# Residual add moved from an accumulating Pool DMA to VectorE, a single-buffered `part`, and a new row split, in a Winograd pre-activation convolution

A Trainium2 kernel in raw Bass, reviewed for correctness before it was run.

## The reference

~~~python
import numpy as np
import jax
import jax.numpy as jnp
def _softmax(x, axis=-1):
    return jax.nn.softmax(x, axis=axis)
def _gelu(x):
    return jax.nn.gelu(x, approximate=True)
def _silu(x):
    return jax.nn.silu(x)
def _sigmoid(x):
    return jax.nn.sigmoid(x)
def _layernorm(x, axis=-1, eps=1e-5):
    m = jnp.mean(x, axis=axis, keepdims=True)
    v = jnp.var(x, axis=axis, keepdims=True)
    return (x - m) / jnp.sqrt(v + eps)
def _scatter_add(tgt, idx, src, axis=0):
    return tgt.at[idx].add(src)
def _segment_sum(src, seg, n):
    return jax.ops.segment_sum(src, seg, n)
kernel_name = 'mk_conv_preact_d1_conv_nchw192_834165'
def setup_inputs(seed: int = 0):
    np.random.seed(seed)
    _w = jnp.asarray
    def _rec_inputs():
        import jax
        import jax.numpy as jnp
        _gk = jax.random.key(seed)
        x = -0.000357 + 1 * jax.random.normal(jax.random.fold_in(_gk, 1), (32, 192, 56, 56), jnp.float32)
        return x
    x = _rec_inputs()
    def _L0_conv_setup():
        import jax, jax.numpy as jnp
        import numpy as np
        B, CIN, H, W = (32, 192, 56, 56)
        COUT, K, PAD, STRIDE = (192, 3, 1, 1)
        key = jax.random.key(seed)
        k1, k2 = jax.random.split(key, 2)
        x = jax.random.normal(k1, (B, CIN, H, W), dtype=jnp.float32)
        weight = jax.random.normal(k2, (COUT, CIN * K * K), dtype=jnp.float32) * 0.02
        bias = jnp.zeros((COUT,), dtype=jnp.float32)
        return {'x': x, 'weight': weight, 'bias': bias}
    _L0_conv_all = _L0_conv_setup()
    _L0_conv_in = {k: v for k, v in _L0_conv_all.items() if k in ('weight', 'bias', )}
    del _L0_conv_all
    return {
        "x": x,
        "L0_conv_weight": _L0_conv_in["weight"],
        "L0_conv_bias": _L0_conv_in["bias"],
    }
def reference(x, L0_conv_weight, L0_conv_bias):
    import jax
    import jax.numpy as jnp
    def _L0_conv_ref(x, weight, bias):
        import jax, jax.numpy as jnp
        import numpy as np
        B, CIN, H, W = (32, 192, 56, 56)
        COUT, K, PAD, STRIDE = (192, 3, 1, 1)
        xp = jnp.pad(x, ((0, 0), (0, 0), (PAD, PAD), (PAD, PAD)))
        Bn, C, Hp, Wp = xp.shape
        Ho = (Hp - K) // STRIDE + 1
        Wo = (Wp - K) // STRIDE + 1
        patches = jnp.stack([xp[:, :, i:i + Ho * STRIDE:STRIDE, j:j + Wo * STRIDE:STRIDE] for i in range(K) for j in range(K)], axis=2)
        cols = patches.reshape(Bn, C * K * K, Ho * Wo)
        out = jnp.einsum('bkl,ok->bol', cols, weight) + bias[None, :, None]
        return out.reshape(Bn, COUT, Ho, Wo)
    def _gn(v, G=32, eps=1e-5):
        B_, C_, H_, W_ = v.shape
        g = v.reshape(B_, G, C_ // G, H_, W_)
        m = jnp.mean(g, axis=(2, 3, 4), keepdims=True)
        s = jnp.var(g, axis=(2, 3, 4), keepdims=True)
        return ((g - m) / jnp.sqrt(s + eps)).reshape(v.shape)
    def _ln_c(v, eps=1e-6):
        m = jnp.mean(v, axis=1, keepdims=True)
        s = jnp.var(v, axis=1, keepdims=True)
        return (v - m) / jnp.sqrt(s + eps)
    def _ln_t(v, eps=1e-5):
        m = jnp.mean(v, axis=-1, keepdims=True)
        s = jnp.var(v, axis=-1, keepdims=True)
        return (v - m) / jnp.sqrt(s + eps)
    def _to_tokens(v):
        B_, C_, H_, W_ = v.shape
        return v.reshape(B_, C_, H_ * W_).transpose(0, 2, 1)
    def _from_tokens(t, like):
        B_, C_, H_, W_ = like.shape
        return t.transpose(0, 2, 1).reshape(B_, C_, H_, W_)
    x = x + _L0_conv_ref(_gn(x), L0_conv_weight, L0_conv_bias)
    return x
_drawn_inputs = setup_inputs
def setup_inputs(seed=0):
    import zlib
    import numpy as np
    out = dict(_drawn_inputs(seed))
    spreads = {'L0_conv_bias': (0.0, 0.1)}
    factors = {}
    for name, (base, spread) in spreads.items():
        noise = np.random.default_rng([zlib.crc32(name.encode()), seed]).standard_normal(out[name].shape)
        drawn = base * np.exp(spread * noise) if base else spread * noise
        out[name] = jnp.asarray(drawn.astype(out[name].dtype))
    for name, factor in factors.items():
        out[name] = (out[name] * factor).astype(out[name].dtype)
    return out
~~~

## The kernel before

This version passed the check below.

~~~python
from contextlib import ExitStack
import numpy as np
import concourse.bass as bass
from concourse import mybir
F32 = mybir.dt.float32
F16 = mybir.dt.float16
BF16 = mybir.dt.bfloat16
I32 = mybir.dt.int32
ALU = mybir.AluOpType
ACT = mybir.ActivationFunctionType
AX = mybir.AxisListType
P = 128
IMAGES, CH, H, W = 32, 192, 56, 56
REST = CH - P
GROUPS, EPS = 32, 1e-5
PER_GROUP = CH // GROUPS
KX = 3
TAPS = 3 * KX
PAIRS = IMAGES // 2
OUT = 4
POINTS = OUT + 2
TILES = (4, 4, 3, 3)
STEPS = len(TILES)
FIRST_ROW = [OUT * sum(TILES[:j]) for j in range(STEPS)]
MAXT = max(TILES)
WP = W + 2
assert OUT * sum(TILES) == H
SLOT = {1: 0, 3: 1, 2: 2, 4: 3, 0: 4, 5: 5}
BANKS = POINTS // 2
A, B, R = 0, 1, 2
V_SCALE = 32.0
U_SCALE = 2.0 ** 14
LEAST = 2.0 ** -100
EXPONENT = 0x7F800000
PROLOGUE = [(R, 0), (A, 0), (B, 0), (R, 1)]
LEAD = len(PROLOGUE)
def group_matrices():
    a = np.arange(P) // PER_GROUP
    r = (P + np.arange(P) % REST) // PER_GROUP
    image = np.arange(P) // REST
    aa = a[:, None] == a[None]
    ra = r[:, None] == a[None]
    ar = a[:, None] == r[None]
    rr = (r[:, None] == r[None]) & (image[:, None] == image[None])
    mats = [aa, ra & (image[:, None] == 0), ra & (image[:, None] == 1),
            ar & (image[None] == 0), ar & (image[None] == 1), rr]
    return (np.stack(mats, axis=1) / PER_GROUP).astype(np.float32)
AA, RA0, RA1, AR0, AR1, RR = range(6)
def preact_conv(nc, x, w_rows, w_cols, bias, matrices, identity, out):
    with ExitStack() as ctx:
        def sb(name, shape, dt=F32):
            return ctx.enter_context(nc.sbuf_tensor(name, shape, dt))
        def sem(name):
            return ctx.enter_context(nc.semaphore(name))
        xt = sb("xt", [P, 2, 3, H, W])
        norm = sb("norm", [P, 2, OUT * MAXT + 2, W])
        diff = sb("diff", [P, MAXT, OUT, W])
        quad = sb("quad", [P, MAXT, 2, W])
        v = sb("v", [P, MAXT, POINTS, W])
        va = sb("va", [P, 2, 2, 2, MAXT, POINTS, WP], F16)
        vr = sb("vr", [P, 2, MAXT, POINTS, WP], F16)
        st = sb("st", [P, 2, 2, 2, MAXT, POINTS, WP], F16)
        m13 = sb("m13", [P, 2, 2 * MAXT * W])
        sums = sb("sums", [P, 2, 2 * MAXT * W])
        difs = sb("difs", [P, 2, 2 * MAXT * W])
        part = sb("part", [P, 2, MAXT, OUT, W])
        ua = sb("ua", [P, 2, POINTS, KX, CH], F16)
        ur = sb("ur", [P, POINTS, KX, CH], F16)
        ul = sb("ul", [P, POINTS, CH], F16)
        us = sb("us", [P, POINTS, CH], F16)
        mats = sb("mats", [P, 6, P])
        ident = sb("ident", [P, P])
        ones = sb("ones", [P, P])
        biases = sb("biases", [P, 2])
        unscale = sb("unscale", [P, 2])
        minus = sb("minus", [P, 2])
        scales = sb("scales", [P, 6, 2])
        diag = sb("diag", [P, 2, P])
        row_scale = sb("row_scale", [P, CH])
        unread = sb("unread", [P, H * W], BF16)
        total = sb("total", [P, 3])
        neg_mean = sb("neg_mean", [P, 3])
        squares = sb("squares", [P, 3])
        ch_mean = sb("ch_mean", [P, 3])
        ch_var = sb("ch_var", [P, 3])
        mean = sb("mean", [P, 3])
        dev = sb("dev", [P, 3])
        spread = sb("spread", [P, 3])
        ve = sb("ve", [P, 3])
        sd = sb("sd", [P, 3])
        r0 = sb("r0", [P, 3])
        r1 = sb("r1", [P, 3])
        rstd = sb("rstd", [P, 2, 3])
        shift = sb("shift", [P, 2, 3])
        flat = xt[:, 1, :, :, :].rearrange("p u h w -> p (u h w)")
        WIDE = TAPS * CH
        wr = [flat[:, i * WIDE:(i + 1) * WIDE] for i in (0, 1)]
        wc = [flat[:, i * WIDE:(i + 1) * WIDE].rearrange("p (i k o) -> p i k o", i=3, k=KX)
              for i in (2, 3)]
        FU = POINTS * KX * CH
        assert FU == 2 * WIDE
        u = flat[:, 0:FU].rearrange("p (s k o) -> p s k o", s=POINTS, k=KX)
        low_rest = flat[:, 4 * WIDE:4 * WIDE + FU // 2].bitcast(F16)\
            .rearrange("p (s k o) -> p s k o", s=POINTS, k=KX)
        ps = ctx.enter_context(nc.psum_tensor("ps", [P, 8, 512], F32))
        STAT = 2 * BANKS
        x_loaded = [[sem(f"x_loaded{p}{t}") for t in range(3)] for p in range(2)]
        rows_loaded = sem("rows_loaded")
        cols_loaded = sem("cols_loaded")
        const_loaded = sem("const_loaded")
        cleared = sem("cleared")
        set_dve = sem("set_dve")
        diag_ready = sem("diag_ready")
        spread_out = sem("spread_out")
        weights_ready = sem("weights_ready")
        summed = sem("summed")
        moments_in = sem("moments_in")
        moments_out = sem("moments_out")
        var_ready = sem("var_ready")
        sd_ready = sem("sd_ready")
        stat_dve = sem("stat_dve")
        rstd_ready = sem("rstd_ready")
        sp_passed = sem("sp_passed")
        edged = sem("edged")
        normed = sem("normed")
        diffed = sem("diffed")
        v_ready = sem("v_ready")
        high_ready = sem("high_ready")
        low_ready = [sem(f"low_ready{t}") for t in range(3)]
        stacked = [sem("stacked0"), sem("stacked1")]
        products = sem("products")
        m13_ready = sem("m13_ready")
        halves = sem("halves")
        combined = sem("combined")
        finished = sem("finished")
        added = sem("added")
        in_place = sem("in_place")
        pool_passed = sem("pool_passed")
        y_stored = [sem("y_stored0"), sem("y_stored1")]
        STACK_INC = 8 * 16
        UNIT_INC = [16, 16, 32]
        PAIR_STORED = STEPS * sum(UNIT_INC)
        FREE = 2
        CREDIT = 16
        def outside(j):
            return (j == 0) + (j == STEPS - 1)
        def edges_before(j, t):
            order = [(R, 0), (A, 0), (B, 0), (R, 1), (A, 1), (B, 1), (R, 2), (A, 2), (B, 2), (R, 3), (A, 3), (B, 3)]
            return sum(outside(jj) for _, jj in order[:order.index((t, j)) + 1])
        block = ctx.enter_context(nc.Block())
        @block.sync
        def _(sp):
            def load(first, par):
                for t in (A, B):
                    sp.dma_start(xt[:, par, t], x[bass.ds(first + t, 1), 0:P].rearrange("n c h w -> (n c) h w"))\
                      .then_inc(x_loaded[par][t], 16)
                for i in (0, 1):
                    sp.dma_start(xt[i * REST:(i + 1) * REST, par, R],
                                 x[bass.ds(first + i, 1), P:CH].rearrange("n c h w -> (n c) h w"))\
                      .then_inc(x_loaded[par][R], 16)
            def store(first, par, t, j):
                rows = slice(FIRST_ROW[j], FIRST_ROW[j] + OUT * TILES[j])
                if t != R:
                    sp.dma_start(out[bass.ds(first + t, 1), 0:P, rows].rearrange("n c h w -> (n c) h w"),
                                 xt[:, par, t, rows]).then_inc(y_stored[par], 16)
                else:
                    for i in (0, 1):
                        sp.dma_start(out[bass.ds(first + i, 1), P:CH, rows].rearrange("n c h w -> (n c) h w"),
                                     xt[i * REST:(i + 1) * REST, par, t, rows]).then_inc(y_stored[par], 16)
            def stack(j, sp_):
                n = TILES[j] * POINTS * WP
                for i in (0, 1):
                    mine = slice(i * REST, (i + 1) * REST)
                    high = vr[mine, 0].rearrange("p t s c -> p (t s c)")
                    low = vr[mine, 1].rearrange("p t s c -> p (t s c)")
                    s1 = st[:, sp_, i, 0].rearrange("p t s c -> p (t s c)")
                    s2 = st[:, sp_, i, 1].rearrange("p t s c -> p (t s c)")
                    sp.dma_start(s1[0:REST, 0:n], high[:, 0:n]).then_inc(stacked[sp_], 16)
                    sp.dma_start(s1[REST:P, 0:n], low[:, 0:n]).then_inc(stacked[sp_], 16)
                    sp.dma_start(s2[0:REST, 0:n], high[:, 0:n]).then_inc(stacked[sp_], 16)
                    sp.dma_start(s2[REST:P, 0:n - 1], high[:, 1:n]).then_inc(stacked[sp_], 16)
            sp.dma_start(wr[0], w_rows[0:P]).then_inc(rows_loaded, 16)
            for i in (0, 1):
                sp.dma_start(wr[1][i * REST:(i + 1) * REST], w_rows[P:CH]).then_inc(rows_loaded, 16)
            sp.dma_start(mats[:], matrices).then_inc(const_loaded, 16)
            sp.dma_start(ident[:], identity).then_inc(const_loaded, 16)
            sp.dma_start(biases[:, 0:1], bias[0:P]).then_inc(const_loaded, 16)
            for i in (0, 1):
                sp.dma_start(biases[i * REST:(i + 1) * REST, 1:2], bias[P:CH]).then_inc(const_loaded, 16)
            load(0, 0)
            sp.dma_start(wc[0], w_cols[0:P]).then_inc(cols_loaded, 16)
            for i in (0, 1):
                sp.dma_start(wc[1][i * REST:(i + 1) * REST], w_cols[P:CH]).then_inc(cols_loaded, 16)
            for par in (0, 1):
                sp.sem_inc(y_stored[par], CREDIT)
            for k in (0, 1):
                sp.wait_ge(low_ready[R], k + 1)
                stack(k, k % 2)
            sp.wait_ge(weights_ready, 1)
            def body(m, last=False):
                for par in (0, 1):
                    final = last and par == 1
                    first = 4 * m + 2 * par
                    if not final:
                        sp.wait_ge(y_stored[1 - par], PAIR_STORED * (m + par) + CREDIT)
                        sp.sem_inc(sp_passed, 1)
                        load(first + 2, 1 - par)
                    for j in range(STEPS):
                        k = 8 * m + 4 * par + j
                        for t in (A, B, R):
                            sp.wait_ge(in_place, 3 * k + t + 1 + FREE)
                            sp.sem_inc(sp_passed, 1)
                            store(first, par, t, j)
                        if not (final and j >= 2):
                            sp.wait_ge(low_ready[R], k + 3)
                            sp.sem_inc(sp_passed, 1)
                            sp.wait_ge(products, 3 * BANKS * (k + 1))
                            stack((j + 2) % STEPS, j % 2)
            with sp.Fori(0, PAIRS // 2 - 1) as m:
                body(m)
            body(PAIRS // 2 - 1, last=True)
            for par in (0, 1):
                sp.wait_ge(y_stored[par], PAIR_STORED * PAIRS // 2 + CREDIT)
        @block.tensor
        def _(pe):
            def average(rnd):
                src = (ch_mean, spread)[rnd]
                terms = [(A, [(AA, A), (RA0, R)]), (B, [(AA, B), (RA1, R)]), (R, [(AR0, A), (AR1, B), (RR, R)])]
                for t, parts in terms:
                    for i, (mat, s) in enumerate(parts):
                        mm = nc.tensor.matmul(ps[:, STAT + rnd, t:t + 1], mats[:, mat], src[:, s:s + 1],
                                              start=(i == 0), stop=(i == len(parts) - 1))
                mm.then_inc(moments_out, 1)
            def bank_of_products(b, g_par, t, j):
                n, kp = TILES[j], j % 2
                images = (t,) if t != R else (0, 1)
                couts = slice(0, P) if t != R else slice(P, CH)
                for s in (2 * b, 2 * b + 1):
                    at_cols = slice((s % 2) * n * W, (s % 2 + 1) * n * W)
                    def parts(i, part, kx):
                        return va[:, kp, i, part, 0:n, s, kx:kx + W]
                    def stacks(i, which, kx):
                        return st[:, kp, i, which, 0:n, s, kx:kx + W]
                    terms = []
                    for kx in range(KX):
                        terms += [(ua[:, 0, s, kx, couts], parts, 0, kx),
                                  (ua[:, 1, s, kx, couts], parts, 0, kx),
                                  (ua[:, 0, s, kx, couts], parts, 1, kx)]
                    terms += [(ur[:, s, kx, couts], stacks, 0, kx) for kx in range(KX)]
                    terms += [(ul[:, s, couts], stacks, 0, KX - 1), (us[:, s, couts], stacks, 1, 0)]
                    for i_term, (lhs, tile_of, which, kx) in enumerate(terms):
                        for i in images:
                            at = slice(0, P) if t != R else slice(i * REST, (i + 1) * REST)
                            mm = nc.tensor.matmul(ps[at, BANKS * g_par + b, at_cols], lhs, tile_of(i, which, kx),
                                                  start=(i_term == 0), stop=(i_term == len(terms) - 1))
                mm.then_inc(products, 1)
            pe.wait_ge(const_loaded, 80)
            pe.wait_ge(cleared, 1)
            pe.wait_ge(diag_ready, 1)
            nc.tensor.matmul(ps[:, 0, 0:P], ones[:], diag[:, 0], start=True, stop=True)
            nc.tensor.matmul(ps[:, 1, 0:REST], ones[0:REST], diag[0:REST, 1, 0:REST], start=True, stop=True)\
              .then_inc(spread_out, 1)
            for rnd in (0, 1):
                pe.wait_ge(moments_in, rnd + 1)
                average(rnd)
            pe.wait_ge(weights_ready, 1)
            def body(n, last=False):
                for j in range(STEPS):
                    k = STEPS * n + j
                    for t in (A, B, R):
                        g_par = (j + t) % 2
                        if t != R:
                            pe.wait_ge(low_ready[t], k + 1)
                        if t == A:
                            pe.wait_ge(stacked[j % 2], STACK_INC * (2 * n + j // 2 + 1))
                        for b in range(BANKS):
                            rnd = {(2, B, 0): 0, (2, R, 0): 1}.get((j, t, b))
                            if rnd is not None and not last:
                                pe.wait_ge(moments_in, 2 * n + 3 + rnd)
                                average(rnd)
                            pe.wait_ge((m13_ready, halves, finished)[b], 3 * k + t + 1)
                            bank_of_products(b, g_par, t, j)
            with pe.Fori(0, PAIRS - 1) as n:
                body(n)
            body(PAIRS - 1, last=True)
        @block.scalar
        def _(act):
            SUM_STEPS = 7
            def x_flat(par, t):
                return xt[:, par, t].rearrange("p h w -> p (h w)")
            def sum_x(p, par, t, m):
                act.wait_ge(x_loaded[par][t], UNIT_INC[t] * (m + 1))
                if not (isinstance(p, int) and p == 0 and t == A):
                    act.wait_ge(summed, SUM_STEPS * p + t)
                nc.scalar.activation(unread[:], x_flat(par, t), ACT.Copy, accum_out=total[:, t:t + 1])\
                  .then_inc(summed, 1)
            def negate_means(p):
                act.wait_ge(summed, SUM_STEPS * p + 3)
                nc.scalar.mul(neg_mean[:], total[:], -1.0 / (H * W)).then_inc(summed, 1)
            def sum_squares(p, par, t):
                act.wait_ge(summed, SUM_STEPS * p + 4 + t)
                nc.scalar.activation(unread[:], x_flat(par, t), ACT.Square, bias=neg_mean[:, t:t + 1],
                                     accum_out=squares[:, t:t + 1]).then_inc(summed, 1)
            def deviation(p):
                act.wait_ge(var_ready, p + 1)
                nc.scalar.activation(sd[:], ve[:], ACT.Sqrt).then_inc(sd_ready, 1)
            def normalise(q_par, t, par, j):
                first, n = FIRST_ROW[j] - 1, OUT * TILES[j] + 2
                top, bottom = max(first, 0), min(first + n, H)
                nc.scalar.activation(norm[:, q_par, top - first:bottom - first], xt[:, par, t, top:bottom],
                                     ACT.Identity, bias=shift[:, par, t:t + 1], scale=rstd[:, par, t:t + 1])\
                  .then_inc(normed, 1)
            def high(q, t, j):
                n = TILES[j]
                act.wait_ge(v_ready, q + 1)
                to = va[:, j % 2, t, 0, 0:n] if t != R else vr[:, 0, 0:n]
                nc.scalar.copy(to[:, :, :, 1:1 + W].rearrange("p t s c -> p (t s) c"),
                               v[:, 0:n].rearrange("p t s c -> p (t s) c")).then_inc(high_ready, 1)
            for t in (A, B, R):
                sum_x(0, 0, t, 0)
            negate_means(0)
            for t in (A, B, R):
                sum_squares(0, 0, t)
            deviation(0)
            act.wait_ge(cleared, 3)
            act.wait_ge(const_loaded, 80)
            act.wait_ge(rstd_ready, 1)
            normalise(0, R, 0, 0)
            following = PROLOGUE[1:] + [(A, 1)]
            for q, (t, k) in enumerate(PROLOGUE):
                if q:
                    act.wait_ge(v_ready, q)
                nt, nk = following[q]
                normalise((q + 1) % 2, nt, 0, nk)
                if (t, k) == (R, 1):
                    act.wait_ge(stacked[0], STACK_INC)
                high(q, t, k)
            def m1_m3(k, j, t):
                n, g_par, c = TILES[j] * W, (j + t) % 2, t // 2
                act.wait_ge(products, BANKS * (3 * k + t) + 1)
                act.wait_ge(halves, 3 * k + t + 1)
                bank = ps[:, BANKS * g_par]
                nc.scalar.activation(m13[:, g_par, 0:n], bank[:, 0:n], ACT.Identity,
                                     bias=biases[:, c:c + 1], scale=unscale[:, c:c + 1])
                nc.scalar.mul(m13[:, g_par, n:2 * n], bank[:, n:2 * n], unscale[:, c:c + 1])\
                  .then_inc(m13_ready, 1)
            act.wait_ge(weights_ready, 1)
            m1_m3(0, 0, A)
            def body(m, last=False):
                for par in (0, 1):
                    final = last and par == 1
                    p, p_par = 2 * m + par + 1, 1 - par
                    for j in range(STEPS):
                        k = 8 * m + 4 * par + j
                        for t in (A, B, R):
                            if (j, t) == (2, B) and not final:
                                deviation(p)
                            ahead = {A: 1, B: 1, R: 2}[t]
                            if not (final and j + ahead >= STEPS):
                                if t == R:
                                    act.wait_ge(stacked[(j + 1) % 2],
                                                STACK_INC * (4 * m + 2 * par + (j + 1) // 2 + 1))
                                high(LEAD + 3 * k + t, t, (j + ahead) % STEPS)
                            if t != R:
                                m1_m3(k, j, t + 1)
                            elif not (final and j == STEPS - 1):
                                m1_m3(k + 1, (j + 1) % STEPS, A)
                            nt, nj = (t + 1) % 3, j + {A: 1, B: 2, R: 2}[t]
                            if (j, t) == (2, B) and not final:
                                act.wait_ge(rstd_ready, p + 1)
                            if not (final and nj >= STEPS):
                                normalise((LEAD + j + t + 1) % 2, nt, (par + nj // STEPS) % 2, nj % STEPS)
                            if final:
                                continue
                            if (j, t) == (0, B):
                                sum_x(p, p_par, A, m + par)
                            if (j, t) == (0, R):
                                sum_x(p, p_par, B, m + par)
                                sum_x(p, p_par, R, m + par)
                            if (j, t) == (1, A):
                                negate_means(p)
                                sum_squares(p, p_par, A)
                            if (j, t) == (1, B):
                                sum_squares(p, p_par, B)
                                sum_squares(p, p_par, R)
            with act.Fori(0, PAIRS // 2 - 1) as m:
                body(m)
            body(PAIRS // 2 - 1, last=True)
        @block.gpsimd
        def _(pool):
            def body(m):
                for par in (0, 1):
                    for j in range(STEPS):
                        n, rows = TILES[j], slice(FIRST_ROW[j], FIRST_ROW[j] + OUT * TILES[j])
                        for t in (A, B, R):
                            k = 8 * m + 4 * par + j
                            pool.wait_ge(finished, 3 * k + t + 1 + FREE)
                            pool.sem_inc(pool_passed, 1)
                            pool.dma_start(xt[:, par, t, rows].rearrange("p h c -> p (h c)"),
                                           part[:, (j + t) % 2, 0:n].rearrange("p t i c -> p (t i c)"),
                                           accum_op=ALU.add).then_inc(added, 16)
                            pool.wait_ge(added, 16 * (3 * k + t + 1))
                            pool.sem_inc(in_place, 1)
            with pool.Fori(0, PAIRS // 2) as m:
                body(m)
        @block.vector
        def _(dve):
            setup_steps = [0]
            def link(ins):
                setup_steps[0] += 1
                ins.then_inc(set_dve, 1)
                dve.wait_ge(set_dve, setup_steps[0])
            CHAIN = 13
            def link_stat(ins, p, i):
                ins.then_inc(stat_dve, 1)
                dve.wait_ge(stat_dve, CHAIN * p + i)
            def channel_moments(p):
                dve.wait_ge(summed, 7 * p + 7)
                link_stat(nc.vector.tensor_scalar(ch_mean[:], neg_mean[:], -1.0, None, ALU.mult), p, 1)
                link_stat(nc.vector.tensor_scalar(ch_var[:], squares[:], 1.0 / (H * W), None, ALU.mult), p, 2)
                dve.sem_inc(moments_in, 1)
            def group_mean(p):
                dve.wait_ge(moments_out, 2 * p + 1)
                link_stat(nc.vector.tensor_copy(mean[:], ps[:, STAT, 0:3]), p, 3)
                link_stat(nc.vector.tensor_tensor(dev[:], ch_mean[:], mean[:], ALU.subtract), p, 4)
                link_stat(nc.vector.tensor_tensor(dev[:], dev[:], dev[:], ALU.mult), p, 5)
                link_stat(nc.vector.tensor_tensor(spread[:], dev[:], ch_var[:], ALU.add), p, 6)
                dve.sem_inc(moments_in, 1)
            def group_var(p):
                dve.wait_ge(moments_out, 2 * p + 2)
                link_stat(nc.vector.tensor_scalar(ve[:], ps[:, STAT + 1, 0:3], EPS, None, ALU.add), p, 7)
                dve.sem_inc(var_ready, 1)
            def group_rstd(p, par):
                dve.wait_ge(sd_ready, p + 1)
                link_stat(nc.vector.reciprocal(r0[:], sd[:]), p, 8)
                link_stat(nc.vector.tensor_tensor(r1[:], ve[:], r0[:], ALU.mult), p, 9)
                link_stat(nc.vector.scalar_tensor_tensor(r1[:], r1[:], -0.5, r0[:], ALU.mult, ALU.mult), p, 10)
                link_stat(nc.vector.tensor_scalar(r1[:], r1[:], V_SCALE, 1.5 * V_SCALE, ALU.mult, ALU.add), p, 11)
                link_stat(nc.vector.tensor_tensor(rstd[:, par], r0[:], r1[:], ALU.mult), p, 12)
                link_stat(nc.vector.scalar_tensor_tensor(shift[:, par], mean[:], -1.0, rstd[:, par],
                                                         ALU.mult, ALU.mult), p, 13)
                dve.sem_inc(rstd_ready, 1)
            def set_edges(q_par, j):
                if j == 0:
                    nc.vector.memset(norm[:, q_par, 0], 0.0).then_inc(edged, 1)
                if j == STEPS - 1:
                    nc.vector.memset(norm[:, q_par, OUT * TILES[j] + 1], 0.0).then_inc(edged, 1)
            def differences(q, q_par, j, p, t):
                n = TILES[j]
                dve.wait_ge(normed, q + 1)
                if outside(j):
                    dve.wait_ge(edged, 6 * p + edges_before(j, t))
                g = norm[:, q_par]
                nc.vector.tensor_tensor(diff[:, 0:n].rearrange("p t i c -> p (t i c)"),
                                        g[:, 2:OUT * n + 2].rearrange("p h c -> p (h c)"),
                                        g[:, 0:OUT * n].rearrange("p h c -> p (h c)"), ALU.subtract)
                d12 = g[:, 1:1 + OUT * n].rearrange("p (t i) c -> p t (i c)", i=OUT)[:, :, 0:2 * W]
                d34 = g[:, 1:1 + OUT * n].rearrange("p (t i) c -> p t (i c)", i=OUT)[:, :, 2 * W:4 * W]
                nc.vector.scalar_tensor_tensor(quad[:, 0:n].rearrange("p t i c -> p t (i c)"), d12, -4.0, d34,
                                               ALU.mult, ALU.add).then_inc(diffed, 1)
            def transform(q, j):
                n = TILES[j]
                dve.wait_ge(diffed, q + 1)
                d01 = diff[:, 0:n, 0:2].rearrange("p t i c -> p t (i c)")
                d23 = diff[:, 0:n, 2:4].rearrange("p t i c -> p t (i c)")
                nc.vector.scalar_tensor_tensor(v[:, 0:n, 4:6].rearrange("p t i c -> p t (i c)"), d01, -4.0, d23,
                                               ALU.mult, ALU.add)
                for i, f in ((3, 2.0), (4, -2.0)):
                    nc.vector.scalar_tensor_tensor(v[:, 0:n, SLOT[i]], diff[:, 0:n, 1], f, diff[:, 0:n, 2],
                                                   ALU.mult, ALU.add)
                nc.vector.tensor_tensor(v[:, 0:n, SLOT[1]], quad[:, 0:n, 1], quad[:, 0:n, 0], ALU.add)
                nc.vector.tensor_tensor(v[:, 0:n, SLOT[2]], quad[:, 0:n, 1], quad[:, 0:n, 0], ALU.subtract)\
                  .then_inc(v_ready, 1)
            def low(q, t, j):
                n = TILES[j]
                dve.wait_ge(high_ready, q + 1)
                src = va[:, j % 2, t] if t != R else vr
                view = lambda part_: src[:, part_, 0:n, :, 1:1 + W].rearrange("p t s c -> p (t s) c")
                nc.vector.tensor_tensor(view(1), v[:, 0:n].rearrange("p t s c -> p (t s) c"), view(0),
                                        ALU.subtract).then_inc(low_ready[t], 1)
            def form_halves(k, t, g_par, j):
                n, c = 2 * TILES[j] * W, t // 2
                dve.wait_ge(m13_ready, 3 * k + t + 1 + FREE)
                dve.wait_ge(products, 3 * BANKS * k + BANKS * t + 2)
                m24 = ps[:, BANKS * g_par + 1, 0:n]
                nc.vector.scalar_tensor_tensor(sums[:, g_par, 0:n], m24, unscale[:, c:c + 1], m13[:, g_par, 0:n],
                                               ALU.mult, ALU.add)
                nc.vector.scalar_tensor_tensor(difs[:, g_par, 0:n], m24, minus[:, c:c + 1], m13[:, g_par, 0:n],
                                               ALU.mult, ALU.add).then_inc(halves, 1)
            def combine(k, t, g_par, j, rows):
                n = TILES[j]
                if rows[0] == 0:
                    dve.wait_ge(halves, 3 * k + t + 1 + FREE)
                for row in rows:
                    src, f = (sums, difs)[row % 2], 2.0 ** row
                    one, two = (src[:, g_par, i * n * W:(i + 1) * n * W].rearrange("p (t c) -> p t c", c=W)
                                for i in (0, 1))
                    ins = nc.vector.scalar_tensor_tensor(part[:, g_par, 0:n, row], two, f, one, ALU.mult, ALU.add)
                if rows[-1] == OUT - 1:
                    ins.then_inc(combined, 1)
            def finish(k, t, g_par, j):
                n, c = TILES[j], t // 2
                dve.wait_ge(combined, 3 * k + t + 1)
                dve.wait_ge(products, 3 * BANKS * k + BANKS * t + 3)
                for i, row in ((0, 0), (1, 3)):
                    m = ps[:, BANKS * g_par + 2, i * n * W:(i + 1) * n * W].rearrange("p (t c) -> p t c", c=W)
                    y = part[:, g_par, 0:n, row]
                    ins = nc.vector.scalar_tensor_tensor(y, m, unscale[:, c:c + 1], y, ALU.mult, ALU.add)
                ins.then_inc(finished, 1)
            nc.vector.memset(ones[:], 1.0).then_inc(cleared, 1)
            for tile_ in (va[:].rearrange("p a b c t s w -> p (a b c t s) w"),
                          vr[:].rearrange("p c t s w -> p (c t s) w")):
                nc.vector.memset(tile_[:, :, 0:WP:WP - 1], 0.0).then_inc(cleared, 1)
            for free in (m13_ready, halves, finished, in_place):
                dve.sem_inc(free, FREE)
            dve.wait_ge(rows_loaded, 48)
            for c in (0, 1):
                nc.vector.tensor_reduce(scales[:, 0, c:c + 1], wr[c], AX.X, ALU.max).then_inc(set_dve, 1)
                nc.vector.tensor_reduce(scales[:, 1, c:c + 1], wr[c], AX.X, ALU.min).then_inc(set_dve, 1)
            setup_steps[0] = 4
            dve.wait_ge(set_dve, 4)
            link(nc.vector.scalar_tensor_tensor(scales[:, 2], scales[:, 1], -1.0, scales[:, 0],
                                                ALU.mult, ALU.max))
            link(nc.vector.tensor_scalar(scales[:, 3], scales[:, 2], LEAST, None, ALU.max))
            link(nc.vector.tensor_scalar(scales[:, 4].bitcast(I32), scales[:, 3].bitcast(I32), EXPONENT, None,
                                         ALU.bitwise_and))
            link(nc.vector.tensor_scalar(unscale[:], scales[:, 4], 1.0 / (U_SCALE * V_SCALE), None, ALU.mult))
            link(nc.vector.tensor_scalar(minus[:], unscale[:], -1.0, None, ALU.mult))
            link(nc.vector.reciprocal(scales[:, 5], unscale[:]))
            dve.wait_ge(const_loaded, 80)
            for c in (0, 1):
                link(nc.vector.tensor_scalar(diag[:, c], ident[:], scales[:, 5, c:c + 1], 1.0 / V_SCALE,
                                             ALU.mult, ALU.mult))
            dve.sem_inc(diag_ready, 1)
            dve.wait_ge(spread_out, 1)
            link(nc.vector.tensor_copy(row_scale[:, 0:P], ps[:, 0, 0:P]))
            link(nc.vector.tensor_copy(row_scale[:, P:CH], ps[:, 1, 0:REST]))
            dve.wait_ge(cols_loaded, 48)
            def weights(c):
                g = wc[c]
                for i in range(3):
                    for kx in range(KX):
                        ins = nc.vector.tensor_tensor(g[:, i, kx], g[:, i, kx], row_scale[:], ALU.mult)
                link(ins)
                g0, g1, g2 = (g[:, i].rearrange("p k o -> p (k o)") for i in range(3))
                to = {i: u[:, SLOT[i]].rearrange("p k o -> p (k o)") for i in range(POINTS)}
                nc.vector.tensor_scalar(to[0], g0, 0.25, None, ALU.mult)
                nc.vector.tensor_copy(to[5], g2)
                nc.vector.tensor_tensor(to[1], g0, g2, ALU.add)
                link(nc.vector.scalar_tensor_tensor(to[3], g2, 4.0, g0, ALU.mult, ALU.add))
                nc.vector.tensor_tensor(to[2], to[1], g1, ALU.subtract)
                link(nc.vector.scalar_tensor_tensor(to[4], g1, -2.0, to[3], ALU.mult, ALU.add))
                nc.vector.tensor_tensor(to[1], to[1], g1, ALU.add)
                link(nc.vector.scalar_tensor_tensor(to[3], g1, 2.0, to[3], ALU.mult, ALU.add))
                for i, f in ((1, -1.0 / 6), (2, -1.0 / 6), (3, 1.0 / 24), (4, 1.0 / 24)):
                    ins = nc.vector.tensor_scalar(to[i], to[i], f, None, ALU.mult)
                link(ins)
                high_, low_ = (ua[:, 0], ua[:, 1]) if c == 0 else (ur[:], low_rest)
                link(nc.vector.tensor_copy(high_, u))
                link(nc.vector.tensor_tensor(low_, u, high_, ALU.subtract))
            weights(0)
            channel_moments(0)
            group_mean(0)
            group_var(0)
            group_rstd(0, 0)
            for q_, (_, k) in enumerate(PROLOGUE[:2]):
                set_edges(q_, k)
            for q, (t, k) in enumerate(PROLOGUE):
                differences(q, q % 2, k, 0, t)
                if q == 1:
                    set_edges(0, PROLOGUE[2][1])
                transform(q, k)
                low(q, t, k)
                if q == 0:
                    weights(1)
                    for i in (0, 1):
                        mine = slice(i * REST, (i + 1) * REST)
                        link(nc.vector.tensor_copy(us[mine], low_rest[mine, :, i]))
                    link(nc.vector.tensor_copy(ul[:], low_rest[:, :, KX - 1]))
                    dve.sem_inc(weights_ready, 1)
            def body(m, last=False):
                for par in (0, 1):
                    final = last and par == 1
                    p, p_par = 2 * m + par + 1, 1 - par
                    for j in range(STEPS):
                        k = 8 * m + 4 * par + j
                        for t in (A, B, R):
                            g_par = (j + t) % 2
                            q, q_par = LEAD + 3 * k + t, (LEAD + j + t) % 2
                            ahead = {A: 1, B: 1, R: 2}[t]
                            jj = (j + ahead) % STEPS
                            of = 2 * m + par + (j + ahead) // STEPS
                            prepares = not (final and j + ahead >= STEPS)
                            form_halves(k, t, g_par, j)
                            if prepares:
                                differences(q, q_par, jj, of, t)
                            nj = j + {A: 1, B: 2, R: 2}[t]
                            if not (final and nj >= STEPS):
                                set_edges(1 - q_par, nj % STEPS)
                            if not final and (j, t) == (2, B):
                                group_var(p)
                            dve.wait_ge(in_place, 3 * k + t + 1)
                            combine(k, t, g_par, j, (0, 1))
                            if prepares:
                                transform(q, jj)
                            combine(k, t, g_par, j, (2, 3))
                            if not final and (j, t) == (1, R):
                                channel_moments(p)
                            if not final and (j, t) == (2, B):
                                group_rstd(p, p_par)
                            if prepares:
                                low(q, t, jj)
                            finish(k, t, g_par, j)
                            if not final and (j, t) == (2, A):
                                group_mean(p)
            with dve.Fori(0, PAIRS // 2 - 1) as m:
                body(m)
            body(PAIRS // 2 - 1, last=True)
def kernel(x, L0_conv_weight, L0_conv_bias):
    import concourse.bacc as bacc
    from concourse.bass_utils import run_bass_kernel_spmd
    weight = np.ascontiguousarray(L0_conv_weight)
    arrays = {
        "x": np.ascontiguousarray(x),
        "w_rows": weight,
        "w_cols": np.ascontiguousarray(weight.reshape(CH, CH, 3, KX).transpose(1, 2, 3, 0)),
        "bias": np.ascontiguousarray(L0_conv_bias).reshape(CH, 1),
        "matrices": group_matrices(),
        "identity": np.eye(P, dtype=np.float32),
    }
    nc = bacc.Bacc("TRN2", target_bir_lowering=False, num_devices=1)
    args = [nc.dram_tensor(name, a.shape, F32, kind="ExternalInput").ap() for name, a in arrays.items()]
    out = nc.dram_tensor("out", (IMAGES, CH, H, W), F32, kind="ExternalOutput").ap()
    preact_conv(nc, *args, out)
    r = run_bass_kernel_spmd(nc, [arrays], core_ids=[0])
    return r.results[0]["out"]
~~~

## The change

The kernel normalises x by groups, runs a 3x3 convolution as a row-wise F(4,3) Winograd transform in split fp16, and adds the result to x in SBUF before storing it. This version drops the GpSimd block that accumulated `part` into `xt` by DMA. VectorE now adds `part` to the rows of `xt` in `add_x`, `finish` adds the last two products straight into `xt`, and SP stores on `finished`. With no DMA reading `part`, one buffer is enough, and the 14 row tiles are split 4, 4, 4, 2.

~~~diff
--- before.py
+++ after.py
@@ -18,9 +18,9 @@
 TAPS = 3 * KX
 PAIRS = IMAGES // 2
 OUT = 4
 POINTS = OUT + 2
-TILES = (4, 4, 3, 3)
+TILES = (4, 4, 4, 2)
 STEPS = len(TILES)
 FIRST_ROW = [OUT * sum(TILES[:j]) for j in range(STEPS)]
 MAXT = max(TILES)
 WP = W + 2
@@ -62,9 +62,9 @@
         st = sb("st", [P, 2, 2, 2, MAXT, POINTS, WP], F16)
         m13 = sb("m13", [P, 2, 2 * MAXT * W])
         sums = sb("sums", [P, 2, 2 * MAXT * W])
         difs = sb("difs", [P, 2, 2 * MAXT * W])
-        part = sb("part", [P, 2, MAXT, OUT, W])
+        part = sb("part", [P, MAXT, OUT, W])
         ua = sb("ua", [P, 2, POINTS, KX, CH], F16)
         ur = sb("ur", [P, POINTS, KX, CH], F16)
         ul = sb("ul", [P, POINTS, CH], F16)
         us = sb("us", [P, POINTS, CH], F16)
@@ -131,12 +131,10 @@
         products = sem("products")
         m13_ready = sem("m13_ready")
         halves = sem("halves")
         combined = sem("combined")
+        residual = sem("residual")
         finished = sem("finished")
-        added = sem("added")
-        in_place = sem("in_place")
-        pool_passed = sem("pool_passed")
         y_stored = [sem("y_stored0"), sem("y_stored1")]
         STACK_INC = 8 * 16
         UNIT_INC = [16, 16, 32]
         PAIR_STORED = STEPS * sum(UNIT_INC)
@@ -207,9 +205,9 @@
                         load(first + 2, 1 - par)
                     for j in range(STEPS):
                         k = 8 * m + 4 * par + j
                         for t in (A, B, R):
-                            sp.wait_ge(in_place, 3 * k + t + 1 + FREE)
+                            sp.wait_ge(finished, 3 * k + t + 1 + FREE)
                             sp.sem_inc(sp_passed, 1)
                             store(first, par, t, j)
                         if not (final and j >= 2):
                             sp.wait_ge(low_ready[R], k + 3)
@@ -385,25 +383,8 @@
                                 sum_squares(p, p_par, R)
             with act.Fori(0, PAIRS // 2 - 1) as m:
                 body(m)
             body(PAIRS // 2 - 1, last=True)
-        @block.gpsimd
-        def _(pool):
-            def body(m):
-                for par in (0, 1):
-                    for j in range(STEPS):
-                        n, rows = TILES[j], slice(FIRST_ROW[j], FIRST_ROW[j] + OUT * TILES[j])
-                        for t in (A, B, R):
-                            k = 8 * m + 4 * par + j
-                            pool.wait_ge(finished, 3 * k + t + 1 + FREE)
-                            pool.sem_inc(pool_passed, 1)
-                            pool.dma_start(xt[:, par, t, rows].rearrange("p h c -> p (h c)"),
-                                           part[:, (j + t) % 2, 0:n].rearrange("p t i c -> p (t i c)"),
-                                           accum_op=ALU.add).then_inc(added, 16)
-                            pool.wait_ge(added, 16 * (3 * k + t + 1))
-                            pool.sem_inc(in_place, 1)
-            with pool.Fori(0, PAIRS // 2) as m:
-                body(m)
         @block.vector
         def _(dve):
             setup_steps = [0]
             def link(ins):
@@ -494,26 +475,33 @@
                 for row in rows:
                     src, f = (sums, difs)[row % 2], 2.0 ** row
                     one, two = (src[:, g_par, i * n * W:(i + 1) * n * W].rearrange("p (t c) -> p t c", c=W)
                                 for i in (0, 1))
-                    ins = nc.vector.scalar_tensor_tensor(part[:, g_par, 0:n, row], two, f, one, ALU.mult, ALU.add)
+                    ins = nc.vector.scalar_tensor_tensor(part[:, 0:n, row], two, f, one, ALU.mult, ALU.add)
                 if rows[-1] == OUT - 1:
                     ins.then_inc(combined, 1)
-            def finish(k, t, g_par, j):
+            def add_x(k, t, par, j):
+                n = TILES[j]
+                dve.wait_ge(combined, 3 * k + t + 1)
+                y = xt[:, par, t, FIRST_ROW[j]:FIRST_ROW[j] + OUT * n].rearrange("p h c -> p (h c)")
+                nc.vector.tensor_tensor(y, part[:, 0:n].rearrange("p t i c -> p (t i c)"), y, ALU.add)\
+                  .then_inc(residual, 1)
+            def finish(k, t, g_par, par, j):
                 n, c = TILES[j], t // 2
-                dve.wait_ge(combined, 3 * k + t + 1)
+                dve.wait_ge(residual, 3 * k + t + 1)
                 dve.wait_ge(products, 3 * BANKS * k + BANKS * t + 3)
+                y = xt[:, par, t, FIRST_ROW[j]:FIRST_ROW[j] + OUT * n].rearrange("p (t i) c -> p t i c", i=OUT)
                 for i, row in ((0, 0), (1, 3)):
                     m = ps[:, BANKS * g_par + 2, i * n * W:(i + 1) * n * W].rearrange("p (t c) -> p t c", c=W)
-                    y = part[:, g_par, 0:n, row]
-                    ins = nc.vector.scalar_tensor_tensor(y, m, unscale[:, c:c + 1], y, ALU.mult, ALU.add)
+                    ins = nc.vector.scalar_tensor_tensor(y[:, :, row], m, unscale[:, c:c + 1], y[:, :, row],
+                                                         ALU.mult, ALU.add)
                 ins.then_inc(finished, 1)
             nc.vector.memset(ones[:], 1.0).then_inc(cleared, 1)
             for tile_ in (va[:].rearrange("p a b c t s w -> p (a b c t s) w"),
                           vr[:].rearrange("p c t s w -> p (c t s) w")):
                 nc.vector.memset(tile_[:, :, 0:WP:WP - 1], 0.0).then_inc(cleared, 1)
-            for free in (m13_ready, halves, finished, in_place):
-                dve.sem_inc(free, FREE)
+            for banks_free in (m13_ready, halves, finished):
+                dve.sem_inc(banks_free, FREE)
             dve.wait_ge(rows_loaded, 48)
             for c in (0, 1):
                 nc.vector.tensor_reduce(scales[:, 0, c:c + 1], wr[c], AX.X, ALU.max).then_inc(set_dve, 1)
                 nc.vector.tensor_reduce(scales[:, 1, c:c + 1], wr[c], AX.X, ALU.min).then_inc(set_dve, 1)
@@ -598,20 +586,20 @@
                             if not (final and nj >= STEPS):
                                 set_edges(1 - q_par, nj % STEPS)
                             if not final and (j, t) == (2, B):
                                 group_var(p)
-                            dve.wait_ge(in_place, 3 * k + t + 1)
                             combine(k, t, g_par, j, (0, 1))
                             if prepares:
                                 transform(q, jj)
                             combine(k, t, g_par, j, (2, 3))
                             if not final and (j, t) == (1, R):
                                 channel_moments(p)
+                            add_x(k, t, par, j)
                             if not final and (j, t) == (2, B):
                                 group_rstd(p, p_par)
                             if prepares:
                                 low(q, t, jj)
-                            finish(k, t, g_par, j)
+                            finish(k, t, g_par, par, j)
                             if not final and (j, t) == (2, A):
                                 group_mean(p)
             with dve.Fori(0, PAIRS // 2 - 1) as m:
                 body(m)
~~~

## The check

The check is the build for the chip, then a run in the instruction-level simulator with its race detector on. The run must end, and the outputs must be finite and agree with the reference within bounds. The ways it can end:

A. it passes
B. a data race: two accesses to the same memory (SBUF, PSUM or DRAM) that nothing orders, a PSUM bank conflict among them
C. a semaphore race: a wait that different increments can meet, or an increment or clear that is not ordered with a wait and can change what the wait sees
D. deadlock or hang: instructions wait on each other for ever, whether the build finds the cycle, the simulator stops, or the run times out
E. NaN or inf turns up in an output or on the way
F. wrong values: finite, but they differ from the reference by more than the check allows
G. a read of memory that was never written or still holds another tile's data, or an access out of bounds
H. the build refuses the kernel: no space, an operand or instruction that the hardware rules do not allow, or a check of the builder such as low-precision accumulation
I. the chip stops the program with an error

## The review, before the run

**Early overwrite of `xt` (least trusted).** `add_x` now writes the rows of step j before `finish`, while ACT's `normalise` for step j+1 reads row `FIRST_ROW[j+1]-1`, which is the last row of step j.
- Units are normalised in the order R0, A0, B0, R1, A1, B1, R2, and so on. At (j, A) and (j, B), `differences(q, ...)` with q = 4+3k+t handles the same t at step j+1. At (j, R) it handles step j+2.
- Its `dve.wait_ge(normed, q + 1)` comes before `add_x` in program order, so the halo read has completed.
- In the final pair `differences` is skipped at (2, R), but R3 was consumed at (1, R). At j = 3 no later step reads the row.
- The lower halo belongs to step j+1, which is written later. Statistics run on the other parity.

**`xt` against DMA.** Load to VectorE is ordered through `x_loaded`, `sum_x`, the statistics chain, `normalise` and `normed`. VectorE to store uses `sp.wait_ge(finished, 3 * k + t + 1 + FREE)`. The increment sits on the second instruction of `finish`, after the residual wait. A reload waits for `y_stored[1 - par]` at 256·(m+par)+16, which covers every earlier store of that parity.

**`part`, single copy.** Only VectorE touches it.
- `combine` signals `combined` on row 3, and `add_x` waits for 3k+t+1.
- The next unit's `combine` comes after `finish`, which waited for `residual`, so the read has completed.
- The deleted `in_place` wait protected only the DMA's read of `part`. It carried no ACT or PE ordering.

**Same-engine read after write.** `add_x` writes `xt` and signals `residual`. `finish` waits for it before reading rows 0 and 3, and its two writes are disjoint.

**Counts.** `combined`, `residual` and `finished` rise once per unit, 192 units in all, with `finished` starting from 2. PE's bank 2 wait of 3k+t+1 means unit u-2 is finished. (j+t)%2 alternates through (3,R)=1 and then (0,A)=0, so the bank is the right one. Only VectorE increments `finished`. No use of `in_place`, `added` or `pool_passed` remains.

**Deadlock.** `low` at (j, R) needs ACT's `high`, which needs the stack of step j+1. SP issues that stack after unit (j-1, R) finishes, and VectorE has already passed that unit. `finish` needs only PE's third bank of the same unit. SP's dependency is shorter than before.

**Split 4, 4, 4, 2.**
- `FIRST_ROW` is 0, 16, 32, 48, and the sum covers 56 rows.
- A bank holds at most 2·4·56 = 448 fp32 of 512. `norm` has 18 rows and step 2 needs 18.
- At step 3, ACT writes norm rows 0–8 and `set_edges` clears row 9; `differences` reads rows 0–9. The earlier use of row 9 in that buffer is ordered by `normed`, and the next `normalise` into it follows `v_ready`.
- `edges_before` still counts six per pair.
- The element of `st` left out by `0:n - 1` is column 57 of the last point. The shifted stack is read only at columns 0–55.
- The pad columns of `va` and `vr` are cleared for all four tiles.

**Shapes and hardware rules.** `y` is [128, 4n·56] in `add_x` and [128, n, 56] per row in `finish`, matching `part` and the PSUM slice. Each instruction has at most one PSUM input, as the PSUM page in the Trainium skill requires. All operands start at partition 0. SBUF use falls.

**Values.** x + `part` + m·`unscale` is the old sum in another fp32 order. Rows 0 and 3 still receive slots 4 and 5, and the bias still enters once through `m1_m3`.

Chances: A 92%, B 3%, C 1%, D 1%, E 0.5%, F 1%, G 0.5%, H 1%, I 0%.
Forecast: A

## The result

The version passed the check.

## Why

The pass agrees with a reading in which every ordering duty of the old `in_place` chain either disappears or passes to a semaphore still present. No run with a line left out is shown, so the slips below are reasoned and not run.

**Halo row of `xt`.** `add_x` overwrites rows `FIRST_ROW[j]` up to the row before `FIRST_ROW[j+1]`. That last row is also the top halo which ACT's `normalise` reads for step j+1. For A and B, the differences of step j+1 belong to the same unit, and `dve.wait_ge(normed, q + 1)` stands before `add_x` on VectorE. For R, step j+1 was consumed one R unit earlier, because `ahead` is 2. In the last pair, R step 3 is consumed at (1, R), and step 3 has no successor. Without that `normed` wait ahead of `add_x`, ACT's read would have been unordered with the write in most A and B units, and the halo could hold x plus `part`.

**Two additions to `xt` on one engine.** `finish` reads rows 0 and 3 that `add_x` has just written. `dve.wait_ge(residual, 3 * k + t + 1)` orders them. The Trainium skill's VectorE page says the engine's drain does not make such a read safe. Without this wait, in most units no semaphore would have stood between that write and that read.

**One `part` buffer.** Its writer and its reader are now both VectorE. The next unit's `combine` follows `finish`, which has waited for `residual`, so the read of `part` is over. Keeping the Pool DMA with a single buffer would have needed a wait for the previous unit's DMA; the old wait reached back two units.

**Stores and reloads.** SP waits for `finished` at 3k+t+1+2, one per completed unit above the initial `FREE`. The increment is on the second instruction of `finish`. A signal at `add_x` would have released rows 0 and 3 without the last products. A reload still waits for `y_stored` at 256 per earlier pair of that parity, plus the credit of 16.

**Bank reuse.** PE's wait on `finished` for its third bank means unit u-2 is complete, since the counter starts at 2. `(j + t) % 2` alternates through all 12 units and into the next pair, so u-2 is the last user of that bank. Dropping `finished` from the credit loop would have made PE's first bank-2 wait unsatisfiable, because VectorE's first `finish` waits for those products.

**The new split.** The row starts are 0, 16, 32 and 48, covering 56 rows. A bank holds 2·4·56 = 448 of 512 values. Step 2 now needs all 18 rows of `norm`. Step 3 uses ten: ACT writes rows 0–8, and `set_edges` clears row 9 through `OUT * TILES[j] + 1`. A five-tile step would have needed 560 values in a bank.

**Values.** `add_x` gives x plus `part`, and `finish` adds slots 4 and 5 to rows 0 and 3. The bias enters once, in `m1_m3`. Only the fp32 order of addition changes.

The evidence is one pass of each version. It does not show the error margin, the speed, or which waits the race detector would miss if they were removed.

## On a chip

Nothing shown ran on a chip, so speed and chip numerics stay open. One example is the `Sqrt` activation: the skill's ScalarE page measures it off by up to 58 ULP on inputs in [1, 2), the code follows it with a correction step in `group_rstd`, and nothing shown says whether the simulator reproduces that error.

## The review in hindsight

The forecast was right. The deciding step was asking who else reads the rows that `add_x` now overwrites before `finish`, finding the one-row halo of the next step, and tying its read to `dve.wait_ge(normed, q + 1)` earlier in the same VectorE program, with R and the last pair treated separately.

The second useful step was asking what VectorE's `in_place` wait had protected. It guarded only the DMA's read of `part`, and with that read gone one buffer is enough.

One phrase is looser than the code. "All operands start at partition 0" holds for the VectorE instructions the change adds or rewrites, but not for the whole kernel, where `us[mine]` starts at partition 64 in one setup copy. That copy is unchanged and its source starts at the same partition, so the conclusion is untouched.

## What to carry to other kernels

When an addition in place moves from a late DMA to a compute engine, list every other reader of the destination, halo rows included, and find the wait that puts each read before the new write. When a semaphore is removed, write down each ordering it gave and show that each has either lost its purpose or found another carrier. Where one VectorE instruction reads what an earlier one wrote, check that a semaphore orders them. When a tile split changes, recount bank capacity, scratch rows and edge rows for every step.
